# A change to a kernel

A Trainium2 kernel in Tile. Each change is traced through the code before it is run; then its result is given, and at the end why.

## The kernel

This version passes the check below.

~~~python
from contextlib import ExitStack
import concourse.bass as bass
import concourse.tile as tile
from concourse import mybir
from concourse.masks import make_identity
from concourse._compat import with_exitstack
F32 = mybir.dt.float32
F32R = mybir.dt.float32r
I32 = mybir.dt.int32
AF = mybir.ActivationFunctionType
ALU = mybir.AluOpType
AX = mybir.AxisListType
PSUM = bass.MemoryType.PSUM
B, N, D, S, DF = 4, 512, 256, 64, 1024
NT = N // 128
EPS = 1e-6
SCALE = 0.25
BIG = 1e30
def rowb(ap, n=128):
    return ap.unsqueeze(0).broadcast_to([n, ap.shape[-1]])
def raw(ap):
    return ap.bitcast(F32)
class Stream:
    def __init__(self, gen):
        self.gen, self.used, self.done = gen, 0.0, False
    def step(self):
        try:
            self.used += next(self.gen) or 1.0
        except StopIteration:
            self.done = True
def side_by_side(*streams):
    live = [[s, s.used, q] for s, q in streams if not s.done]
    while live:
        e = min(live, key=lambda e: (e[0].used - e[1]) / e[2])
        s, start, quota = e
        if s.used - start >= quota - 1e-6:
            live.remove(e)
            continue
        s.step()
        if s.done:
            live.remove(e)
def run(gen):
    for _ in gen:
        pass
@with_exitstack
def tile_pixart2(ctx: ExitStack, tc: tile.TileContext, a: dict, out: bass.AP):
    nc = tc.nc
    pe, dve, act, pool, sp = nc.tensor, nc.vector, nc.scalar, nc.gpsimd, nc.sync
    const = ctx.enter_context(tc.tile_pool(name="const", bufs=1))
    wts = ctx.enter_context(tc.tile_pool(name="wts", bufs=1))
    work = ctx.enter_context(tc.tile_pool(name="work", bufs=2))
    psum = ctx.enter_context(tc.tile_pool(name="psum", bufs=2, space=PSUM))
    dram = ctx.enter_context(tc.tile_pool(name="dram", bufs=2, space=bass.MemoryType.DRAM))
    def mm_bank(name):
        return psum.tile([128, 512], F32, name=name, tag="mm", bufs=3)
    ident = const.tile([128, 128], F32, name="ident")
    make_identity(nc, ident)
    mhalf = const.tile([128, 4], F32, name="mhalf")
    pool.memset(mhalf, -0.5)
    ones = const.tile([2, 64], F32R, name="ones")
    pool.memset(raw(ones), 1.0)
    x = [const.tile([128, NT, D], F32, name=f"x{b}") for b in range(B)]
    condT = const.tile([128, 2, B], F32, name="condT")
    siluT = const.tile([128, 2, B], F32, name="siluT")
    NQ = 3
    Qs = [const.tile([128, 2, 512], F32R, name=f"Qs{i}") for i in range(NQ)]
    Ks = [const.tile([128, 2, 512], F32R, name=f"Ks{i}") for i in range(NQ)]
    Vs = [const.tile([128, NT, 8, 48], F32, name=f"Vs{i}") for i in range(2)]
    Qx = const.tile([128, 2, 512], F32R, name="Qx")
    Kd = [dram.tile([B, 128, 8, 128], F32R, name=f"Kd{l}", bufs=1) for l in range(2)]
    Vd = [dram.tile([B, 128, 8, 48], F32, name=f"Vd{l}", bufs=1) for l in range(2)]
    L0 = dict(pre="L0_xcond_", mod="ada_w", modb="ada_b", qkv="qkv_w", qkvb="qkv_b", sp="sa_proj_w", spb="sa_proj_b",
              q="q_w", qb="q_b", kv="kv_w", kvb="kv_b", cp="ca_proj_w", cpb="ca_proj_b",
              f1="fc1_w", f1b="fc1_b", f2="fc2_w", f2b="fc2_b", lnctx=False, mask=True, gelu=AF.Gelu)
    L1 = dict(pre="L1_xcond_", mod="W_mod", modb="b_mod", qkv="W_qkv", qkvb="b_qkv", sp="W_proj", spb="b_proj",
              q="W_qc", qb="b_qc", kv="W_kvc", kvb="b_kvc", cp="W_cproj", cpb="b_cproj",
              f1="W_mlp1", f1b="b_mlp1", f2="W_mlp2", f2b="b_mlp2", lnctx=True, mask=False, gelu=AF.Gelu_apprx_tanh)
    LAY = (L0, L1)
    def inp(l, k):
        return a[LAY[l]["pre"] + LAY[l][k]]
    def split_into(wh, wl, src, ncol, eng_h, eng_l, nm):
        nk = wh.shape[1]
        if ncol <= 256:
            pieces = [(slice(c, c + 2), slice(0, ncol)) for c in range(0, nk, 2)]
        else:
            pieces = [(slice(c, c + 1), slice(f, min(ncol, f + 512))) for c in range(nk) for f in range(0, ncol, 512)]
        for i, (cs, fs) in enumerate(pieces):
            shape = [cs.stop - cs.start, fs.stop - fs.start]
            stg = work.tile([128] + shape, F32, name=f"stg{nm}{i}", tag="gt", bufs=3)
            sp.dma_start(out=stg, in_=src[:, cs, fs])
            eng_h.tensor_copy(wh[:, cs, fs], stg)
            eng_l.tensor_tensor(wl[:, cs, fs], stg, raw(wh[:, cs, fs]), ALU.subtract)
    def load_split(l, key, nk, ncol, eng_h, eng_l):
        wh = wts.tile([128, nk, ncol], F32R, name=f"{key}H{l}", tag=f"{key}H")
        wl = wts.tile([128, nk, ncol], F32R, name=f"{key}L{l}", tag=f"{key}L")
        split_into(wh, wl, inp(l, key).rearrange("(c p) f -> p c f", p=128), ncol, eng_h, eng_l, f"{key}{l}")
        return wh, wl
    def load_cols(l, key, n):
        t = wts.tile([128, n], F32, name=f"{key}c{l}", tag=f"{key}c")
        sp.dma_start(out=t, in_=inp(l, key).rearrange("(j p) -> p j", p=128))
        return t
    def load_row(l, key, lo, hi):
        t = wts.tile([128, hi - lo], F32, name=f"{key}r{l}", tag=f"{key}r")
        sp.dma_start(out=t, in_=rowb(inp(l, key)[lo:hi]))
        return t
    W = [dict(), dict()]
    def prods(out, lhs, rhs, start=True, stop=True):
        n = len(lhs)
        for i, ((lh, ll), (rh, rl)) in enumerate(zip(lhs, rhs)):
            pe.matmul(out=out, lhsT=lh, rhs=rh, start=start and i == 0, stop=False)
            pe.matmul(out=out, lhsT=lh, rhs=rl, start=False, stop=False)
            pe.matmul(out=out, lhsT=ll, rhs=rh, start=False, stop=stop and i == n - 1)
    def modulation(l):
        w = inp(l, "mod").rearrange("(c p) f -> p c f", p=128)
        mb = load_cols(l, "modb", 12)
        m = {}
        for name, i, plus in (("sh_a", 0, False), ("s1_a", 1, True), ("sh_m", 3, False), ("s1_m", 4, True)):
            wt = work.tile([128, 2, 256], F32, name=f"mw{l}{i}", tag="P", bufs=5)
            sp.dma_start(out=wt, in_=w[:, :, i * 256:(i + 1) * 256])
            t = wts.tile([128, 2, B], F32, name=f"{name}{l}", tag=f"{name}{l}")
            ps = mm_bank(f"modp{l}{i}")
            for j in range(2):
                for c in range(2):
                    pe.matmul(out=ps[:, j * 4:j * 4 + 4], lhsT=wt[:, c, j * 128:(j + 1) * 128], rhs=siluT[:, c, :],
                              start=c == 0, stop=c == 1)
            for j in range(2):
                if plus:
                    dve.tensor_scalar(t[:, j, :], ps[:, j * 4:j * 4 + 4], mb[:, 2 * i + j:2 * i + j + 1], 1.0, ALU.add, ALU.add)
                else:
                    dve.tensor_scalar(t[:, j, :], ps[:, j * 4:j * 4 + 4], mb[:, 2 * i + j:2 * i + j + 1], None, ALU.add)
            m[name] = t
        for name, i in (("g_a", 2), ("g_m", 5)):
            wt = work.tile([128, 2, 256], F32, name=f"mw{l}{i}", tag="P", bufs=5)
            sp.dma_start(out=wt, in_=w[:, :, i * 256:(i + 1) * 256])
            ps = mm_bank(f"modp{l}{i}")
            for c in range(2):
                pe.matmul(out=ps[0:B, 0:256], lhsT=siluT[:, c, :], rhs=wt[:, c, :], start=c == 0, stop=c == 1)
            bt = work.tile([B, 256], F32, name=f"mgb{l}{i}", tag="xn", bufs=3)
            sp.dma_start(out=bt, in_=rowb(inp(l, "modb")[i * 256:(i + 1) * 256], B))
            gt = work.tile([B, 256], F32, name=f"mg{l}{i}", tag="xn", bufs=3)
            dve.tensor_tensor(gt, ps[0:B, 0:256], bt, ALU.add)
            gd = dram.tile([B, 256], F32, name=f"{name}d{l}", tag=f"{name}d{l}", bufs=1)
            sp.dma_start(out=gd, in_=gt)
            m[name] = gd
        W[l]["m"] = m
    def ln_stats(xt, n, nm):
        st = work.tile([128, n, 6], F32, name=f"st{nm}", tag="st")
        mv = work.tile([128, n, 2], F32, name=f"mv{nm}", tag="mv")
        for t in range(n):
            dve.bn_stats(st[:, t, :], xt[:, t, :])
            dve.bn_aggr(mv[:, t, :], st[:, t, :])
        ve = work.tile([128, n], F32, name=f"ve{nm}", tag="ve")
        pool.tensor_scalar(ve, mv[:, :, 1], EPS, None, ALU.add)
        rs = work.tile([128, n], F32, name=f"rs{nm}", tag="rs")
        pool.tensor_tensor(rs, ve, mhalf[:, 0:n], ALU.pow)
        return mv, rs
    def new_T(nm):
        return work.tile([128, 2, 2, 512], F32R, name=f"T{nm}", tag="T", bufs=2)
    def ln_T(l, b, nm, sh, s1):
        mv, rs = ln_stats(x[b], NT, nm)
        yield
        pts = [mm_bank(f"lnp{nm}{c}") for c in range(2)]
        for t in range(NT):
            xn = work.tile([128, D], F32, name=f"xn{nm}{t}", tag="xn", bufs=3)
            dve.tensor_scalar(xn, x[b][:, t, :], mv[:, t, 0:1], rs[:, t:t + 1], ALU.subtract, ALU.mult)
            for c in range(2):
                pe.transpose(pts[c][:, t * 128:(t + 1) * 128], xn[:, c * 128:(c + 1) * 128], ident)
            yield
        T = new_T(nm)
        for c in range(2):
            if sh is None:
                act.copy(T[:, 0, c, :], pts[c])
                dve.tensor_tensor(T[:, 1, c, :], pts[c], raw(T[:, 0, c, :]), ALU.subtract)
            else:
                shc, s1c = sh[:, c, b:b + 1], s1[:, c, b:b + 1]
                act.activation(T[:, 0, c, :], pts[c], AF.Identity, bias=shc, scale=s1c)
                hm = work.tile([128, 512], F32, name=f"hm{nm}{c}", tag="gt", bufs=3)
                dve.tensor_scalar(hm, raw(T[:, 0, c, :]), shc, None, ALU.subtract)
                dve.scalar_tensor_tensor(T[:, 1, c, :], pts[c], s1c, hm, ALU.mult, ALU.subtract)
            yield
        yield T
    def tchunks(T, lo, hi):
        return [(T[:, 0, c, lo:hi], T[:, 1, c, lo:hi]) for c in range(2)]
    def wchunks(w, lo, hi):
        return [(w[0][:, c, lo:hi], w[1][:, c, lo:hi]) for c in range(w[0].shape[1])]
    def project_split(T, w, lo, bias, ncols, order, nm):
        ps = mm_bank(f"pr{nm}")
        prods(ps[:, :ncols], wchunks(w, lo, lo + 128), T)
        cmp = work.tile([128, 3, 512], F32R, name=f"cmp{nm}", tag="cmp", bufs=3)
        h, dup, lw = order
        act.activation(cmp[:, h, :ncols], ps[:, :ncols], AF.Identity, bias=bias)
        dve.scalar_tensor_tensor(cmp[:, lw, :ncols], ps[:, :ncols], bias, raw(cmp[:, h, :ncols]), ALU.add, ALU.subtract)
        dve.tensor_copy(cmp[:, dup, :ncols], raw(cmp[:, h, :ncols]))
        return cmp
    Q_ORD = (0, 2, 1)
    K_ORD = (0, 1, 2)
    class Job:
        pass
    def pre(job):
        l, b, nm = job.l, job.b, f"a{job.n}"
        m = W[l]["m"]
        for r in ln_T(l, b, nm, m["sh_a"], m["s1_a"]):
            job.T = r
            yield
        for t2 in range(2):
            ps = mm_bank(f"vp{nm}{t2}")
            for i in range(2):
                t = 2 * t2 + i
                prods(ps[:, i * 256:(i + 1) * 256], tchunks(job.T, t * 128, (t + 1) * 128), wchunks(W[l]["qkv"], 512, 768))
            for i in range(2):
                put_v(job.V[:, 2 * t2 + i], ps[:, i * 256:(i + 1) * 256], W[l]["bv"])
            yield 6
    def qk(job, j):
        l, nm = job.l, f"a{job.n}{j}"
        w, bc = W[l]["qkv"], W[l]["qkvbc"]
        T = tchunks(job.T, 0, 512)
        q = project_split(T, w, j * 128, bc[:, j:j + 1], 512, Q_ORD, f"q{nm}")
        yield 6
        k = project_split(T, w, 256 + j * 128, bc[:, 2 + j:3 + j], 512, K_ORD, f"k{nm}")
        yield 6
        job.qk[j] = (q, k)
    def stack(job, qd):
        n = (4 * job.n + qd) % NQ
        q, k = job.qk[qd // 2]
        to_stack(Qs[n], q, qd % 2)
        to_stack(Ks[n], k, qd % 2)
        job.QK[qd] = (Qs[n], Ks[n])
    def to_stack(dst, cmp, half):
        for hh in range(4):
            h8, r = half * 4 + hh, 64 * (hh % 2)
            sp.dma_start(out=raw(dst[r:r + 48, hh // 2, :]), in_=raw(cmp[16 * h8:16 * h8 + 16, :, :]))
    def put_v(dst, ps, bias):
        r = lambda ap: ap.rearrange("p (i u d) -> p i u d", u=2, d=16)
        o = bass.AP(tensor=dst.tensor, offset=dst.offset, ap=[dst.ap[0], (48, 8), (32, 2), (1, 16)])
        dve.tensor_tensor(o, r(ps), r(bias), ALU.add)
    def neg_max_rows(mx, Q, nm):
        mhl = work.tile([128, 4, 2, 4], F32R, name=f"mhl{nm}", tag="mhl")
        dve.tensor_copy(mhl[:, :, 0, :], mx)
        dve.tensor_tensor(mhl[:, :, 1, :], mx, raw(mhl[:, :, 0, :]), ALU.subtract)
        pm = mm_bank(f"pm{nm}")
        for qt in range(4):
            pe.transpose(pm[0:8, qt * 128:(qt + 1) * 128], raw(mhl[:, qt]).rearrange("p u h -> p (u h)"), ident)
        mr = work.tile([8, 512], F32R, name=f"mr{nm}", tag="gt", bufs=3)
        act.copy(mr, pm[0:8, :])
        for u in range(2):
            for par in range(2):
                r = 64 * par + 48 + u
                sp.dma_start(out=raw(Q[r:r + 1, :, :]), in_=raw(mr[u * 4 + par * 2:u * 4 + par * 2 + 2, :]))
    def self_pass1(job, qd):
        nm = f"s{job.n}_{qd}"
        Q, K = job.QK[qd]
        mx = work.tile([128, 4, 4], F32, name=f"mx{nm}", tag="mx")
        for i in range(2):
            for par in range(2):
                r = 64 * par
                for qt in range(4):
                    s = psum.tile([128, 512], F32, name=f"S{nm}{i}{par}{qt}", tag="S", bufs=2)
                    pe.matmul(out=s, lhsT=Q[r:r + 48, i, qt * 128:(qt + 1) * 128], rhs=K[r:r + 48, i, :], start=True, stop=True)
                    k = par * 2 + i
                    dve.tensor_reduce(mx[:, qt, k:k + 1], s, AX.X, ALU.max, negate=True)
                    yield 1
        neg_max_rows(mx, Q, nm)
        yield 1
    def normalize(pv, otok, qd, nm):
        oraw = work.tile([128, 512], F32, name=f"or{nm}", tag="oraw", bufs=2)
        act.copy(oraw, pv)
        pt = mm_bank(f"op{nm}")
        for qt in range(4):
            pe.transpose(pt[:, qt * 128:(qt + 1) * 128], oraw[:, qt * 128:(qt + 1) * 128], ident)
        rl = work.tile([128, 4, 2, 2], F32, name=f"rl{nm}", tag="rl")
        p0 = pt.ap[0] if hasattr(pt, "ap") else None
        lv = pt.rearrange("p (t i c) -> p t i c", t=4, i=2)
        for par in range(2):
            dve.reciprocal(rl[:, :, :, par], lv[:, :, :, 16 + 16 * par])
        ov = otok.rearrange("p t (q i u d) -> p t q i u d", q=4, i=2, u=2)
        for par in range(2):
            dve.tensor_tensor(ov[:, :, qd, :, par, :], lv[:, :, :, 48 * par:48 * par + 16],
                              rl[:, :, :, par].unsqueeze(3).broadcast_to([128, 4, 2, 16]), ALU.mult)
    def self_pass2(job, qd):
        nm = f"t{job.n}_{qd}"
        Q, K = job.QK[qd]
        pv = psum.tile([128, 512], F32, name=f"pv{nm}", tag="pv", bufs=1)
        for kt in range(4):
            P = []
            for g in range(4):
                i, par = g // 2, g % 2
                r = 64 * par
                st = psum.tile([128, 512], F32, name=f"ST{nm}{kt}{g}", tag="ST", bufs=2)
                pe.matmul(out=st, lhsT=K[r:r + 64, i, kt * 128:(kt + 1) * 128], rhs=Q[r:r + 64, i, :], start=True, stop=True)
                p = work.tile([128, 512], F32, name=f"P{nm}{kt}{g}", tag="P", bufs=5)
                act.activation(p, st, AF.Exp, scale=SCALE)
                P.append(p)
                yield 1
            for g in range(4):
                v = job.V[:, kt, 2 * qd + g // 2, 16 * (g % 2):16 * (g % 2) + 32]
                pe.matmul(out=pv[32 * g:32 * g + 32, :], lhsT=v, rhs=P[g], start=kt == 0, stop=kt == 3)
            yield 4
        normalize(pv, job.otok, qd, nm)
        yield 1
    def tok_T(otok, nm):
        pts = [mm_bank(f"tp{nm}{c}") for c in range(2)]
        T = new_T(nm)
        for c in range(2):
            for t in range(NT):
                pe.transpose(pts[c][:, t * 128:(t + 1) * 128], otok[:, t, c * 128:(c + 1) * 128], ident)
            act.copy(T[:, 0, c, :], pts[c])
            dve.tensor_tensor(T[:, 1, c, :], pts[c], raw(T[:, 0, c, :]), ALU.subtract)
        return T
    def add_gated(ps, b, t, bias, gate, nm):
        tmp = work.tile([128, 2, D], F32, name=f"gt{nm}", tag="gt", bufs=3)
        dve.tensor_tensor(tmp, ps.rearrange("p (t d) -> p t d", t=2), bias.unsqueeze(1).broadcast_to([128, 2, D]), ALU.add)
        pool.tensor_tensor(tmp, tmp, gate.unsqueeze(1).broadcast_to([128, 2, D]), ALU.mult)
        pool.tensor_tensor(x[b][:, t:t + 2, :], x[b][:, t:t + 2, :], tmp, ALU.add)
    def gate_row(l, name, b, nm):
        g = work.tile([128, D], F32, name=f"{name}{nm}", tag=name, bufs=1)
        sp.dma_start(out=g, in_=W[l]["m"][name][b:b + 1, :].broadcast_to([128, D]))
        return g
    def post(job):
        l, b, nm = job.l, job.b, f"p{job.n}"
        w, m = W[l], W[l]["m"]
        last = l == 0 and b == B - 1
        g_a = gate_row(l, "g_a", b, nm)
        g_m = gate_row(l, "g_m", b, nm)
        Kc = work.tile([128, 8, 128], F32R, name=f"Kc{nm}", tag="Kc", bufs=1)
        sp.dma_start(out=raw(Kc), in_=raw(Kd[l][b]))
        Vc = work.tile([128, 8, 48], F32, name=f"Vc{nm}", tag="Vc", bufs=1)
        sp.dma_start(out=Vc, in_=Vd[l][b])
        T = tok_T(job.otok, f"o{nm}")
        yield 2
        for t in range(0, NT, 2):
            ps = mm_bank(f"sp{nm}{t}")
            for i in range(2):
                prods(ps[:, i * 256:(i + 1) * 256], tchunks(T, (t + i) * 128, (t + i + 1) * 128), wchunks(w["sp"], 0, D))
            add_gated(ps, b, t, w["spbr"], g_a, f"{nm}{t}")
            yield 6
        if last:
            load_sp(l + 1)
        for r in ln_T(l, b, f"c{nm}", None, None):
            T = r
            yield
        for t in range(0, NT, 2):
            pool.tensor_tensor(x[b][:, t:t + 2, :], x[b][:, t:t + 2, :],
                               w["cpbr"].unsqueeze(1).broadcast_to([128, 2, D]), ALU.add)
        job.otok = work.tile([128, NT, D], F32, name=f"oc{nm}", tag="otok", bufs=2)
        for j in range(2):
            cmp = project_split(tchunks(T, 0, 512), w["q"], j * 128, w["qbc"][:, j:j + 1], 512, Q_ORD, f"qc{nm}{j}")
            yield 6
            for half in range(2):
                qd = 2 * j + half
                cn = f"{nm}{qd}"
                Q = Qx
                to_stack(Q, cmp, half)
                for par in range(2):
                    r = 64 * par + 48
                    sp.dma_start(out=raw(Q[r:r + 2, :, :]), in_=raw(Ks[0][52:54, :, :]))
                mx = work.tile([128, 4, 4], F32, name=f"mx{cn}", tag="mx")
                for i in range(2):
                    s = mm_bank(f"cS{cn}{i}")
                    for qt in range(4):
                        pe.matmul(out=s[:, qt * 128:(qt + 1) * 128], lhsT=Q[:, i, qt * 128:(qt + 1) * 128],
                                  rhs=Kc[:, 2 * qd + i, :], start=True, stop=True)
                    dve.tensor_reduce(mx[:, :, i::2], s.rearrange("p (t u k) -> p t u k", t=4, u=2), AX.X, ALU.max, negate=True)
                    yield 2
                neg_max_rows(mx, Q, cn)
                yield 1
                pv = mm_bank(f"pv{cn}")
                P = []
                for i in range(2):
                    st = psum.tile([128, 512], F32, name=f"cT{cn}{i}", tag="ST", bufs=2)
                    pe.matmul(out=st, lhsT=Kc[:, 2 * qd + i, :], rhs=Q[:, i, :], start=True, stop=True)
                    p = work.tile([128, 512], F32, name=f"cP{cn}{i}", tag="P", bufs=5)
                    if LAY[l]["mask"]:
                        act.activation(p, st, AF.Exp, bias=mbias[:, b:b + 1], scale=SCALE)
                    else:
                        act.activation(p, st, AF.Exp, scale=SCALE)
                    P.append(p)
                for g in range(4):
                    i, par = g // 2, g % 2
                    r = 64 * par
                    pe.matmul(out=pv[32 * g:32 * g + 32, :], lhsT=Vc[r:r + 64, 2 * qd + i, 16 * par:16 * par + 32],
                              rhs=P[i][r:r + 64, :], start=True, stop=True)
                yield 6
                normalize(pv, job.otok, qd, cn)
                yield 1
        if last:
            load_q(l + 1)
        T = tok_T(job.otok, f"x{nm}")
        yield 2
        for t in range(0, NT, 2):
            ps = mm_bank(f"cp{nm}{t}")
            for i in range(2):
                prods(ps[:, i * 256:(i + 1) * 256], tchunks(T, (t + i) * 128, (t + i + 1) * 128), wchunks(w["cp"], 0, D))
            xv = x[b][:, t:t + 2, :]
            dve.tensor_tensor(xv, ps.rearrange("p (t d) -> p t d", t=2), xv, ALU.add)
            yield 6
        if last:
            load_cp(l + 1)
        for r in ln_T(l, b, f"m{nm}", m["sh_m"], m["s1_m"]):
            T = r
            yield
        for hf in range(2):
            G = work.tile([128, 8, 256], F32, name=f"G{nm}{hf}", tag="G", bufs=1)
            for f2 in range(4):
                ps = mm_bank(f"f1{nm}{hf}{f2}")
                for i in range(2):
                    f = 2 * f2 + i
                    prods(ps[:, i * 256:(i + 1) * 256], wchunks(w["f1"], f * 128, (f + 1) * 128), tchunks(T, hf * 256, (hf + 1) * 256))
                for i in range(2):
                    f = 2 * f2 + i
                    act.activation(G[:, f, :], ps[:, i * 256:(i + 1) * 256], AF.Identity, bias=w["f1bc"][:, f:f + 1])
                yield 6
            if last and hf == 1:
                load_f1(l + 1)
            act.activation(G, G, LAY[l]["gelu"])
            ps = mm_bank(f"f2{nm}{hf}")
            for f2 in range(4):
                fs = slice(2 * f2, 2 * f2 + 2)
                H = work.tile([128, 2, 256], F32R, name=f"H{nm}{hf}{f2}", tag="H", bufs=2)
                L = work.tile([128, 2, 256], F32R, name=f"L{nm}{hf}{f2}", tag="L", bufs=2)
                dve.tensor_copy(H, G[:, fs, :])
                pool.tensor_tensor(L, G[:, fs, :], raw(H), ALU.subtract)
                for i in range(2):
                    prods(ps[:, i * 256:(i + 1) * 256],
                          [(H[:, u, i * 128:(i + 1) * 128], L[:, u, i * 128:(i + 1) * 128]) for u in range(2)],
                          [(w["f2"][0][:, 2 * f2 + u, :], w["f2"][1][:, 2 * f2 + u, :]) for u in range(2)],
                          start=f2 == 0 and i == 0, stop=f2 == 3 and i == 1)
                yield 6
            add_gated(ps, b, 2 * hf, w["f2br"], g_m, f"{nm}f{hf}")
            if l == 1:
                sp.dma_start(out=out[b].rearrange("(t p) d -> p t d", p=128)[:, 2 * hf:2 * hf + 2, :], in_=x[b][:, 2 * hf:2 * hf + 2, :])
            yield 1
        if last:
            load_f2(l + 1)
    mbias = const.tile([128, B], F32, name="mbias")
    def cross_prep(l):
        nm = f"k{l}"
        kt = work.tile([128, 2, 2, 512], F32R, name=f"kvT{l}", tag="G", bufs=1)
        kh, kl = kt[:, 0], kt[:, 1]
        split_into(kh, kl, inp(l, "kv").rearrange("(c p) f -> p c f", p=128), 512, dve, pool, f"kv{l}")
        kvw = (kh, kl)
        kvbc = load_cols(l, "kvb", 4)
        bvc = work.tile([128, D], F32, name=f"bvc{l}", tag="xn", bufs=3)
        sp.dma_start(out=bvc, in_=rowb(inp(l, "kvb")[256:512]))
        yield
        ct = work.tile([128, 2, D], F32, name=f"ctx{l}", tag="gt", bufs=3)
        cv = a["ctx_1024"].rearrange("(i b) s d -> i b s d", b=2)
        for i in range(2):
            for bb in range(2):
                sp.dma_start(out=ct[64 * bb:64 * bb + 64, i, :], in_=cv[i, bb])
        if LAY[l]["lnctx"]:
            mv, rs = ln_stats(ct, 2, nm)
            for i in range(2):
                pool.tensor_scalar(ct[:, i, :], ct[:, i, :], mv[:, i, 0:1], rs[:, i:i + 1], ALU.subtract, ALU.mult)
        T = new_T(nm)
        Td = T.rearrange("p h c (b u s) -> p h c b u s", b=B, u=2)
        for c in range(2):
            ps = mm_bank(f"ctp{nm}{c}")
            for i in range(2):
                pe.transpose(ps[:, i * 128:(i + 1) * 128], ct[:, i, c * 128:(c + 1) * 128], ident)
            pd = ps[:, 0:256].rearrange("p (b s) -> p b s", b=B)
            for u in range(2):
                act.copy(Td[:, 0, c, :, u, :], pd)
                dve.tensor_tensor(Td[:, 1, c, :, u, :], pd, raw(Td[:, 0, c, :, u, :]), ALU.subtract)
        yield
        tk = [(Td[:, 0, c, :, 0, :], Td[:, 1, c, :, 0, :]) for c in range(2)]
        for j in range(2):
            cmp = project_split(tk, kvw, j * 128, kvbc[:, j:j + 1], 256, K_ORD, f"kc{nm}{j}")
            for hh in range(8):
                r = 64 * (hh % 2)
                p = 4 * j + hh // 2
                src = raw(cmp[16 * hh:16 * hh + 16, :, 0:256]).rearrange("p g (b s) -> p g b s", b=B)
                for b in range(B):
                    sp.dma_start(out=raw(Kd[l][b, r:r + 48, p, r:r + 64]), in_=src[:, :, b, :])
            yield
        for b in range(B):
            ps = mm_bank(f"vcp{nm}{b}")
            prods(ps[:, 0:256], [(T[:, 0, c, b * 128:(b + 1) * 128], T[:, 1, c, b * 128:(b + 1) * 128]) for c in range(2)],
                  wchunks(kvw, 256, 512))
            vt = work.tile([128, 8, 48], F32, name=f"vt{nm}{b}", tag="Vc", bufs=1)
            pool.memset(vt[:, :, 16:32], 1.0)
            put_v(vt, ps[:, 0:256], bvc)
            sp.dma_start(out=Vd[l][b], in_=vt)
            yield
        if LAY[l]["mask"]:
            for par in range(2):
                r = 64 * par + 50
                for b in range(B):
                    sp.dma_start(out=raw(Kd[l][b, r:r + 1, :, 64 * par:64 * par + 64]),
                                 in_=raw(mrow[:, b * S:(b + 1) * S]).unsqueeze(1).broadcast_to([1, 8, S]))
    def load_layer(l):
        w = W[l]
        w["qkv"] = load_split(l, "qkv", 2, 768, dve, pool)
        w["qkvbc"] = load_cols(l, "qkvb", 6)
        w["bv"] = load_row(l, "qkvb", 512, 768)
    def load_sp(l):
        W[l]["sp"] = load_split(l, "sp", 2, D, dve, pool)
        W[l]["spbr"] = load_row(l, "spb", 0, D)
    def load_q(l):
        W[l]["q"] = load_split(l, "q", 2, D, dve, pool)
        W[l]["qbc"] = load_cols(l, "qb", 2)
    def load_cp(l):
        W[l]["cp"] = load_split(l, "cp", 2, D, dve, pool)
        W[l]["cpbr"] = load_row(l, "cpb", 0, D)
    def load_f1(l):
        W[l]["f1"] = load_split(l, "f1", 2, DF, dve, pool)
        W[l]["f1bc"] = load_cols(l, "f1b", 8)
    def load_f2(l):
        W[l]["f2"] = load_split(l, "f2", 8, D, dve, pool)
        W[l]["f2br"] = load_row(l, "f2b", 0, D)
    sp.dma_start(out=x[0], in_=a["x"][0].rearrange("(t p) d -> p t d", p=128))
    for c in range(2):
        sp.dma_start(out=condT[:, c, :], in_=a["cond_1024"][:, c * 128:(c + 1) * 128].rearrange("b p -> p b"))
    act.activation(siluT, condT, AF.Silu)
    modulation(0)
    load_layer(0)
    for b in range(1, B):
        sp.dma_start(out=x[b], in_=a["x"][b].rearrange("(t p) d -> p t d", p=128))
    o1 = raw(ones[0:1, :]).unsqueeze(1).broadcast_to([1, 16, 64])
    o2 = raw(ones).unsqueeze(1).broadcast_to([2, 16, 64])
    Kinit = work.tile([128, 8, 128], F32R, name="Kinit", tag="Kc", bufs=1)
    pool.memset(raw(Kinit), 0.0)
    for par in range(2):
        sp.dma_start(out=raw(Kinit[64 * par + 48:64 * par + 50, :, 64 * par:64 * par + 64]), in_=o2[:, 0:8, :])
    for t in Qs + [Qx]:
        pool.memset(raw(t), 0.0)
        for par in range(2):
            sp.dma_start(out=raw(t[64 * par + 50:64 * par + 51, :, :]), in_=o1)
    for t in Ks:
        pool.memset(raw(t), 0.0)
        for par in range(2):
            sp.dma_start(out=raw(t[64 * par + 48:64 * par + 50, :, :]), in_=o2)
    for t in Vs:
        pool.memset(t[:, :, :, 16:32], 1.0)
    for l in range(2):
        for b in range(B):
            sp.dma_start(out=raw(Kd[l][b]), in_=raw(Kinit))
    mu = work.tile([1, B * S], I32, name="mu", tag="xn", bufs=3)
    mrow = const.tile([1, B * S], F32R, name="mrow")
    msk = a["mask_BxS2_bf0"]
    sp.dma_start(out=mu, in_=msk.rearrange("b s -> (b s)").unsqueeze(0))
    pool.tensor_scalar(mrow, mu, -BIG, None, ALU.mult)
    mc = const.tile([128, B], I32, name="mc")
    for u in range(2):
        sp.dma_start(out=mc[64 * u:64 * u + 64, :], in_=msk.rearrange("b s -> s b"))
    pool.tensor_scalar(mbias, mc, -3e38, None, ALU.mult)
    jobs = []
    for n in range(2 * B):
        j = Job()
        j.n, j.l, j.b = n, n // B, n % B
        j.V = Vs[n % 2]
        j.QK, j.qk = {}, {}
        jobs.append(j)
    def prepare():
        load_sp(0)
        yield
        yield from cross_prep(0)
        load_q(0)
        load_cp(0)
        yield
        load_f1(0)
        yield
        load_f2(0)
        modulation(1)
        yield from cross_prep(1)
    def quad(s):
        return jobs[s // 4], s % 4
    NS = 4 * len(jobs)
    QUOTA = 33.0
    for _ in pre(jobs[0]):
        pass
    for j in range(2):
        run(qk(jobs[0], j))
        if j == 0:
            stack(jobs[0], 0)
            stack(jobs[0], 1)
            run(self_pass1(jobs[0], 0))
    head = Stream(prepare())
    bg = None
    for s in range(NS):
        n, u = s // 4, s % 4
        job = jobs[n]
        if u == 0:
            job.otok = work.tile([128, NT, D], F32, name=f"ot{n}", tag="otok", bufs=2)
            if n:
                bg = Stream(post(jobs[n - 1]))
        parts = [(Stream(self_pass2(job, u)), 33.0)]
        if s + 2 < NS:
            stack(*quad(s + 2))
        if s + 1 < NS:
            parts.append((Stream(self_pass1(*quad(s + 1))), 17.0))
        if n == 0:
            parts.append((head, 4.0 if u < 3 else 1e9))
        if bg:
            parts.append((bg, QUOTA if u < 3 else 1e9))
        if n + 1 < len(jobs):
            nxt = jobs[n + 1]
            if u == 0:
                if n + 1 == B:
                    load_layer(1)
                parts.append((Stream(pre(nxt)), 20.0))
            if u == 1:
                parts.append((Stream(qk(nxt, 0)), 12.0))
            if u == 3:
                parts.append((Stream(qk(nxt, 1)), 12.0))
        side_by_side(*parts)
        for st, _ in parts:
            if st is not head and st is not bg:
                while not st.done:
                    st.step()
    last = Stream(post(jobs[-1]))
    while not last.done:
        last.step()
_INS = None
_OUTS = [((4, 512, 256), "float32")]
def kernel(**inputs):
    import numpy as _np
    import concourse.bacc as _bacc
    import concourse.tile as _tile
    from concourse import mybir as _mybir
    from concourse.bass_utils import run_bass_kernel_spmd as _run
    nc = _bacc.Bacc("TRN2", target_bir_lowering=False, num_devices=1)
    arrays, args = {}, {}
    for name, v in inputs.items():
        v = _np.ascontiguousarray(v)
        if v.dtype.kind == "b":
            wide = _np.zeros(v.shape + (4,), _np.uint8)
            wide[..., 0] = v.view(_np.uint8)
            v = wide.view(_np.int32)[..., 0]
        arrays[f"in_{name}_dram"] = v
        args[name] = nc.dram_tensor(f"in_{name}_dram", v.shape, _mybir.dt.from_np(v.dtype), kind="ExternalInput").ap()
    outs = []
    for i, (shape, dtype) in enumerate(_OUTS):
        dt = _mybir.dt.from_np(_np.dtype(dtype))
        outs.append(nc.dram_tensor(f"out_{i}_dram", shape, dt, kind="ExternalOutput").ap())
    with _tile.TileContext(nc, schedule_with_timeline_sim=True) as tc:
        tile_pixart2(tc, args, outs[0])
    r = _run(nc, [arrays], core_ids=[0])
    return r.results[0]["out_0_dram"]
~~~

## The check

Each version is built for the chip and then run in the instruction-level simulator with its race detector on. The run must end, and the outputs must be finite and agree with the reference within bounds. A version can fail by a data race, a semaphore race, a deadlock, NaN or inf, wrong values, a read of memory that it has not written, or a refusal by the build. The simulator fills memory that was never written with NaN and refuses most reads of bytes that still belong to an earlier tile. Tile gives a tile its slot at its first write; tiles of one tag take their slots in the order in which the code first writes them, while other ready work may be reordered; a deadlock over slots is found when the kernel is built. The race detector takes semaphore waits and drains, with what follows from them, as order. Queue order serves between TensorE's matmuls and transposes, except in the row-tile case below; on another engine it does not order a compute instruction's write after an earlier compute instruction's read, whatever the distance. It also counts as data races, when nothing orders them, two engines on one PSUM bank and 32-partition quadrant, reads included; two matmuls from different row tiles of one tiling mode into one bank and quadrant; and two Pool instructions in which different Q7 cores both read or both write the same 16 partitions, the cores being counted from each operand's start partition. A wait on an engine's compute instruction covers its earlier compute instructions. Most reads of SBUF or PSUM bytes last written under another tensor's name are refused, padding included.

## Change 1, to the kernel above

~~~diff
--- before.py
+++ after.py
@@ -57,16 +57,13 @@
     make_identity(nc, ident)
     mhalf = const.tile([128, 4], F32, name="mhalf")
     pool.memset(mhalf, -0.5)
-    ones = const.tile([2, 64], F32R, name="ones")
-    pool.memset(raw(ones), 1.0)
     x = [const.tile([128, NT, D], F32, name=f"x{b}") for b in range(B)]
     condT = const.tile([128, 2, B], F32, name="condT")
     siluT = const.tile([128, 2, B], F32, name="siluT")
     NQ = 3
     Qs = [const.tile([128, 2, 512], F32R, name=f"Qs{i}") for i in range(NQ)]
     Ks = [const.tile([128, 2, 512], F32R, name=f"Ks{i}") for i in range(NQ)]
-    Vs = [const.tile([128, NT, 8, 48], F32, name=f"Vs{i}") for i in range(2)]
-    Qx = const.tile([128, 2, 512], F32R, name="Qx")
+    Qx = [const.tile([128, 2, 512], F32R, name=f"Qx{i}") for i in range(2)]
     Kd = [dram.tile([B, 128, 8, 128], F32R, name=f"Kd{l}", bufs=1) for l in range(2)]
     Vd = [dram.tile([B, 128, 8, 48], F32, name=f"Vd{l}", bufs=1) for l in range(2)]
     L0 = dict(pre="L0_xcond_", mod="ada_w", modb="ada_b", qkv="qkv_w", qkvb="qkv_b", sp="sa_proj_w", spb="sa_proj_b",
@@ -86,7 +83,7 @@
             pieces = [(slice(c, c + 1), slice(f, min(ncol, f + 512))) for c in range(nk) for f in range(0, ncol, 512)]
         for i, (cs, fs) in enumerate(pieces):
             shape = [cs.stop - cs.start, fs.stop - fs.start]
-            stg = work.tile([128] + shape, F32, name=f"stg{nm}{i}", tag="gt", bufs=3)
+            stg = work.tile([128] + shape, F32, name=f"stg{nm}{i}", tag="gt", bufs=2)
             sp.dma_start(out=stg, in_=src[:, cs, fs])
             eng_h.tensor_copy(wh[:, cs, fs], stg)
             eng_l.tensor_tensor(wl[:, cs, fs], stg, raw(wh[:, cs, fs]), ALU.subtract)
@@ -174,7 +171,7 @@
             else:
                 shc, s1c = sh[:, c, b:b + 1], s1[:, c, b:b + 1]
                 act.activation(T[:, 0, c, :], pts[c], AF.Identity, bias=shc, scale=s1c)
-                hm = work.tile([128, 512], F32, name=f"hm{nm}{c}", tag="gt", bufs=3)
+                hm = work.tile([128, 512], F32, name=f"hm{nm}{c}", tag="gt", bufs=2)
                 dve.tensor_scalar(hm, raw(T[:, 0, c, :]), shc, None, ALU.subtract)
                 dve.scalar_tensor_tensor(T[:, 1, c, :], pts[c], s1c, hm, ALU.mult, ALU.subtract)
             yield
@@ -183,17 +180,13 @@
         return [(T[:, 0, c, lo:hi], T[:, 1, c, lo:hi]) for c in range(2)]
     def wchunks(w, lo, hi):
         return [(w[0][:, c, lo:hi], w[1][:, c, lo:hi]) for c in range(w[0].shape[1])]
-    def project_split(T, w, lo, bias, ncols, order, nm):
+    def project_split(T, w, lo, bias, ncols, nm):
         ps = mm_bank(f"pr{nm}")
         prods(ps[:, :ncols], wchunks(w, lo, lo + 128), T)
-        cmp = work.tile([128, 3, 512], F32R, name=f"cmp{nm}", tag="cmp", bufs=3)
-        h, dup, lw = order
-        act.activation(cmp[:, h, :ncols], ps[:, :ncols], AF.Identity, bias=bias)
-        dve.scalar_tensor_tensor(cmp[:, lw, :ncols], ps[:, :ncols], bias, raw(cmp[:, h, :ncols]), ALU.add, ALU.subtract)
-        dve.tensor_copy(cmp[:, dup, :ncols], raw(cmp[:, h, :ncols]))
+        cmp = work.tile([128, 2, 512], F32R, name=f"cmp{nm}", tag="cmp", bufs=2)
+        act.activation(cmp[:, 0, :ncols], ps[:, :ncols], AF.Identity, bias=bias)
+        dve.scalar_tensor_tensor(cmp[:, 1, :ncols], ps[:, :ncols], bias, raw(cmp[:, 0, :ncols]), ALU.add, ALU.subtract)
         return cmp
-    Q_ORD = (0, 2, 1)
-    K_ORD = (0, 1, 2)
     class Job:
         pass
     def pre(job):
@@ -208,27 +201,39 @@
                 t = 2 * t2 + i
                 prods(ps[:, i * 256:(i + 1) * 256], tchunks(job.T, t * 128, (t + 1) * 128), wchunks(W[l]["qkv"], 512, 768))
             for i in range(2):
-                put_v(job.V[:, 2 * t2 + i], ps[:, i * 256:(i + 1) * 256], W[l]["bv"])
+                v = work.tile([128, 8, 48], F32, name=f"V{nm}{2 * t2 + i}", tag="V", bufs=8)
+                pool.memset(v[:, :, 16:32], 1.0)
+                put_v(v, ps[:, i * 256:(i + 1) * 256], W[l]["bv"])
+                job.V.append(v)
             yield 6
     def qk(job, j):
         l, nm = job.l, f"a{job.n}{j}"
         w, bc = W[l]["qkv"], W[l]["qkvbc"]
         T = tchunks(job.T, 0, 512)
-        q = project_split(T, w, j * 128, bc[:, j:j + 1], 512, Q_ORD, f"q{nm}")
+        if j == 0:
+            job.qd = dram.tile([256, 3, 512], F32R, name=f"qd{job.n}", tag="qd", bufs=2)
+            job.kd = dram.tile([256, 3, 512], F32R, name=f"kd{job.n}", tag="kd", bufs=2)
+        put_rows(job.qd, project_split(T, w, j * 128, bc[:, j:j + 1], 512, f"q{nm}"), j, True)
         yield 6
-        k = project_split(T, w, 256 + j * 128, bc[:, 2 + j:3 + j], 512, K_ORD, f"k{nm}")
+        put_rows(job.kd, project_split(T, w, 256 + j * 128, bc[:, 2 + j:3 + j], 512, f"k{nm}"), j, False)
         yield 6
-        job.qk[j] = (q, k)
     def stack(job, qd):
         n = (4 * job.n + qd) % NQ
-        q, k = job.qk[qd // 2]
-        to_stack(Qs[n], q, qd % 2)
-        to_stack(Ks[n], k, qd % 2)
+        to_stack(Qs[n], job.qd, qd)
+        to_stack(Ks[n], job.kd, qd)
         job.QK[qd] = (Qs[n], Ks[n])
-    def to_stack(dst, cmp, half):
-        for hh in range(4):
-            h8, r = half * 4 + hh, 64 * (hh % 2)
-            sp.dma_start(out=raw(dst[r:r + 48, hh // 2, :]), in_=raw(cmp[16 * h8:16 * h8 + 16, :, :]))
+    def put_rows(dst, cmp, j, is_q, n=512):
+        d = dst[128 * j:128 * j + 128]
+        if is_q:
+            sp.dma_start(out=raw(d[:, 0:2, :]), in_=raw(cmp[:, :, 0:n]))
+            sp.dma_start(out=raw(d[:, 2, :]), in_=raw(cmp[:, 0, 0:n]))
+        else:
+            sp.dma_start(out=raw(d[:, 0:2, :]), in_=raw(cmp[:, 0, 0:n]).unsqueeze(1).broadcast_to([128, 2, n]))
+            sp.dma_start(out=raw(d[:, 2, :]), in_=raw(cmp[:, 1, 0:n]))
+    def to_stack(dst, src, qd):
+        v = src.rearrange("(q i p r) g n -> q p (r g) i n", q=4, i=2, p=2)
+        for par in range(2):
+            sp.dma_start(out=raw(dst[64 * par:64 * par + 48, :, :]), in_=raw(v[qd, par]))
     def put_v(dst, ps, bias):
         r = lambda ap: ap.rearrange("p (i u d) -> p i u d", u=2, d=16)
         o = bass.AP(tensor=dst.tensor, offset=dst.offset, ap=[dst.ap[0], (48, 8), (32, 2), (1, 16)])
@@ -240,7 +245,7 @@
         pm = mm_bank(f"pm{nm}")
         for qt in range(4):
             pe.transpose(pm[0:8, qt * 128:(qt + 1) * 128], raw(mhl[:, qt]).rearrange("p u h -> p (u h)"), ident)
-        mr = work.tile([8, 512], F32R, name=f"mr{nm}", tag="gt", bufs=3)
+        mr = work.tile([8, 512], F32R, name=f"mr{nm}", tag="gt", bufs=2)
         act.copy(mr, pm[0:8, :])
         for u in range(2):
             for par in range(2):
@@ -292,7 +297,7 @@
                 P.append(p)
                 yield 1
             for g in range(4):
-                v = job.V[:, kt, 2 * qd + g // 2, 16 * (g % 2):16 * (g % 2) + 32]
+                v = job.V[kt][:, 2 * qd + g // 2, 16 * (g % 2):16 * (g % 2) + 32]
                 pe.matmul(out=pv[32 * g:32 * g + 32, :], lhsT=v, rhs=P[g], start=kt == 0, stop=kt == 3)
             yield 4
         normalize(pv, job.otok, qd, nm)
@@ -307,7 +312,7 @@
             dve.tensor_tensor(T[:, 1, c, :], pts[c], raw(T[:, 0, c, :]), ALU.subtract)
         return T
     def add_gated(ps, b, t, bias, gate, nm):
-        tmp = work.tile([128, 2, D], F32, name=f"gt{nm}", tag="gt", bufs=3)
+        tmp = work.tile([128, 2, D], F32, name=f"gt{nm}", tag="gt", bufs=2)
         dve.tensor_tensor(tmp, ps.rearrange("p (t d) -> p t d", t=2), bias.unsqueeze(1).broadcast_to([128, 2, D]), ALU.add)
         pool.tensor_tensor(tmp, tmp, gate.unsqueeze(1).broadcast_to([128, 2, D]), ALU.mult)
         pool.tensor_tensor(x[b][:, t:t + 2, :], x[b][:, t:t + 2, :], tmp, ALU.add)
@@ -342,46 +347,57 @@
             pool.tensor_tensor(x[b][:, t:t + 2, :], x[b][:, t:t + 2, :],
                                w["cpbr"].unsqueeze(1).broadcast_to([128, 2, D]), ALU.add)
         job.otok = work.tile([128, NT, D], F32, name=f"oc{nm}", tag="otok", bufs=2)
+        def stackx(qd):
+            Q = Qx[qd % 2]
+            to_stack(Q, xd, qd)
+            for par in range(2):
+                sp.dma_start(out=raw(Q[64 * par + 48:64 * par + 50, :, :]), in_=raw(Ks[0][52:54, :, :]))
+        def xpass1(qd):
+            cn, Q = f"{nm}{qd}", Qx[qd % 2]
+            mx = work.tile([128, 4, 4], F32, name=f"mx{cn}", tag="mx")
+            for i in range(2):
+                s = mm_bank(f"cS{cn}{i}")
+                for qt in range(4):
+                    pe.matmul(out=s[:, qt * 128:(qt + 1) * 128], lhsT=Q[:, i, qt * 128:(qt + 1) * 128],
+                              rhs=Kc[:, 2 * qd + i, :], start=True, stop=True)
+                dve.tensor_reduce(mx[:, :, i::2], s.rearrange("p (t u k) -> p t u k", t=4, u=2), AX.X, ALU.max, negate=True)
+                yield 2
+            neg_max_rows(mx, Q, cn)
+            yield 1
+        def xpass2(qd):
+            cn, Q = f"{nm}{qd}", Qx[qd % 2]
+            P = []
+            for i in range(2):
+                st = psum.tile([128, 512], F32, name=f"cT{cn}{i}", tag="ST", bufs=2)
+                pe.matmul(out=st, lhsT=Kc[:, 2 * qd + i, :], rhs=Q[:, i, :], start=True, stop=True)
+                p = work.tile([128, 512], F32, name=f"cP{cn}{i}", tag="P", bufs=5)
+                if LAY[l]["mask"]:
+                    act.activation(p, st, AF.Exp, bias=mbias[:, b:b + 1], scale=SCALE)
+                else:
+                    act.activation(p, st, AF.Exp, scale=SCALE)
+                P.append(p)
+                yield 1
+            pv = mm_bank(f"pv{cn}")
+            for g in range(4):
+                i, par = g // 2, g % 2
+                r = 64 * par
+                pe.matmul(out=pv[32 * g:32 * g + 32, :], lhsT=Vc[r:r + 64, 2 * qd + i, 16 * par:16 * par + 32],
+                          rhs=P[i][r:r + 64, :], start=True, stop=True)
+            yield 4
+            normalize(pv, job.otok, qd, cn)
+            yield 1
+        xd = dram.tile([256, 3, 512], F32R, name=f"xd{nm}", tag="xd", bufs=1)
         for j in range(2):
-            cmp = project_split(tchunks(T, 0, 512), w["q"], j * 128, w["qbc"][:, j:j + 1], 512, Q_ORD, f"qc{nm}{j}")
+            put_rows(xd, project_split(tchunks(T, 0, 512), w["q"], j * 128, w["qbc"][:, j:j + 1], 512, f"qc{nm}{j}"), j, True)
             yield 6
-            for half in range(2):
-                qd = 2 * j + half
-                cn = f"{nm}{qd}"
-                Q = Qx
-                to_stack(Q, cmp, half)
-                for par in range(2):
-                    r = 64 * par + 48
-                    sp.dma_start(out=raw(Q[r:r + 2, :, :]), in_=raw(Ks[0][52:54, :, :]))
-                mx = work.tile([128, 4, 4], F32, name=f"mx{cn}", tag="mx")
-                for i in range(2):
-                    s = mm_bank(f"cS{cn}{i}")
-                    for qt in range(4):
-                        pe.matmul(out=s[:, qt * 128:(qt + 1) * 128], lhsT=Q[:, i, qt * 128:(qt + 1) * 128],
-                                  rhs=Kc[:, 2 * qd + i, :], start=True, stop=True)
-                    dve.tensor_reduce(mx[:, :, i::2], s.rearrange("p (t u k) -> p t u k", t=4, u=2), AX.X, ALU.max, negate=True)
-                    yield 2
-                neg_max_rows(mx, Q, cn)
-                yield 1
-                pv = mm_bank(f"pv{cn}")
-                P = []
-                for i in range(2):
-                    st = psum.tile([128, 512], F32, name=f"cT{cn}{i}", tag="ST", bufs=2)
-                    pe.matmul(out=st, lhsT=Kc[:, 2 * qd + i, :], rhs=Q[:, i, :], start=True, stop=True)
-                    p = work.tile([128, 512], F32, name=f"cP{cn}{i}", tag="P", bufs=5)
-                    if LAY[l]["mask"]:
-                        act.activation(p, st, AF.Exp, bias=mbias[:, b:b + 1], scale=SCALE)
-                    else:
-                        act.activation(p, st, AF.Exp, scale=SCALE)
-                    P.append(p)
-                for g in range(4):
-                    i, par = g // 2, g % 2
-                    r = 64 * par
-                    pe.matmul(out=pv[32 * g:32 * g + 32, :], lhsT=Vc[r:r + 64, 2 * qd + i, 16 * par:16 * par + 32],
-                              rhs=P[i][r:r + 64, :], start=True, stop=True)
-                yield 6
-                normalize(pv, job.otok, qd, cn)
-                yield 1
+        for j in range(2):
+            for qd in (2 * j, 2 * j + 1):
+                if qd >= 2:
+                    yield from xpass2(qd - 2)
+                stackx(qd)
+                yield from xpass1(qd)
+        for qd in (2, 3):
+            yield from xpass2(qd)
         if last:
             load_q(l + 1)
         T = tok_T(job.otok, f"x{nm}")
@@ -442,7 +458,7 @@
         bvc = work.tile([128, D], F32, name=f"bvc{l}", tag="xn", bufs=3)
         sp.dma_start(out=bvc, in_=rowb(inp(l, "kvb")[256:512]))
         yield
-        ct = work.tile([128, 2, D], F32, name=f"ctx{l}", tag="gt", bufs=3)
+        ct = work.tile([128, 2, D], F32, name=f"ctx{l}", tag="gt", bufs=2)
         cv = a["ctx_1024"].rearrange("(i b) s d -> i b s d", b=2)
         for i in range(2):
             for bb in range(2):
@@ -462,15 +478,11 @@
                 act.copy(Td[:, 0, c, :, u, :], pd)
                 dve.tensor_tensor(Td[:, 1, c, :, u, :], pd, raw(Td[:, 0, c, :, u, :]), ALU.subtract)
         yield
+        kr = dram.tile([256, 3, 256], F32R, name=f"kr{l}", tag="kr", bufs=1)
         tk = [(Td[:, 0, c, :, 0, :], Td[:, 1, c, :, 0, :]) for c in range(2)]
         for j in range(2):
-            cmp = project_split(tk, kvw, j * 128, kvbc[:, j:j + 1], 256, K_ORD, f"kc{nm}{j}")
-            for hh in range(8):
-                r = 64 * (hh % 2)
-                p = 4 * j + hh // 2
-                src = raw(cmp[16 * hh:16 * hh + 16, :, 0:256]).rearrange("p g (b s) -> p g b s", b=B)
-                for b in range(B):
-                    sp.dma_start(out=raw(Kd[l][b, r:r + 48, p, r:r + 64]), in_=src[:, :, b, :])
+            cmp = project_split(tk, kvw, j * 128, kvbc[:, j:j + 1], 256, f"kc{nm}{j}")
+            put_rows(kr, cmp, j, False, 256)
             yield
         for b in range(B):
             ps = mm_bank(f"vcp{nm}{b}")
@@ -481,12 +493,16 @@
             put_v(vt, ps[:, 0:256], bvc)
             sp.dma_start(out=Vd[l][b], in_=vt)
             yield
-        if LAY[l]["mask"]:
-            for par in range(2):
-                r = 64 * par + 50
-                for b in range(B):
-                    sp.dma_start(out=raw(Kd[l][b, r:r + 1, :, 64 * par:64 * par + 64]),
+        kv = kr.rearrange("(i p r) g (b s) -> p b (r g) i s", i=8, p=2, b=B)
+        for par in range(2):
+            cs = slice(64 * par, 64 * par + 64)
+            for b in range(B):
+                r = 64 * par
+                sp.dma_start(out=raw(Kd[l][b, r:r + 48, :, cs]), in_=raw(kv[par, b]))
+                if LAY[l]["mask"]:
+                    sp.dma_start(out=raw(Kd[l][b, r + 50:r + 51, :, cs]),
                                  in_=raw(mrow[:, b * S:(b + 1) * S]).unsqueeze(1).broadcast_to([1, 8, S]))
+                yield
     def load_layer(l):
         w = W[l]
         w["qkv"] = load_split(l, "qkv", 2, 768, dve, pool)
@@ -515,22 +531,20 @@
     load_layer(0)
     for b in range(1, B):
         sp.dma_start(out=x[b], in_=a["x"][b].rearrange("(t p) d -> p t d", p=128))
-    o1 = raw(ones[0:1, :]).unsqueeze(1).broadcast_to([1, 16, 64])
-    o2 = raw(ones).unsqueeze(1).broadcast_to([2, 16, 64])
+    ones = work.tile([2, 8, 128], F32R, name="ones", tag="otok", bufs=2)
+    pool.memset(raw(ones), 1.0)
+    o2 = raw(ones).rearrange("p a b -> p (a b)").rearrange("p (i n) -> p i n", i=2)
+    for t in Qs + Qx + Ks:
+        pool.memset(raw(t), 0.0)
+        for par in range(2):
+            if any(t is k for k in Ks):
+                sp.dma_start(out=raw(t[64 * par + 48:64 * par + 50, :, :]), in_=o2)
+            else:
+                sp.dma_start(out=raw(t[64 * par + 50:64 * par + 51, :, :]), in_=o2[0:1])
     Kinit = work.tile([128, 8, 128], F32R, name="Kinit", tag="Kc", bufs=1)
     pool.memset(raw(Kinit), 0.0)
     for par in range(2):
-        sp.dma_start(out=raw(Kinit[64 * par + 48:64 * par + 50, :, 64 * par:64 * par + 64]), in_=o2[:, 0:8, :])
-    for t in Qs + [Qx]:
-        pool.memset(raw(t), 0.0)
-        for par in range(2):
-            sp.dma_start(out=raw(t[64 * par + 50:64 * par + 51, :, :]), in_=o1)
-    for t in Ks:
-        pool.memset(raw(t), 0.0)
-        for par in range(2):
-            sp.dma_start(out=raw(t[64 * par + 48:64 * par + 50, :, :]), in_=o2)
-    for t in Vs:
-        pool.memset(t[:, :, :, 16:32], 1.0)
+        sp.dma_start(out=raw(Kinit[64 * par + 48:64 * par + 50, :, 64 * par:64 * par + 64]), in_=raw(ones)[:, :, 0:64])
     for l in range(2):
         for b in range(B):
             sp.dma_start(out=raw(Kd[l][b]), in_=raw(Kinit))
@@ -547,7 +561,7 @@
     for n in range(2 * B):
         j = Job()
         j.n, j.l, j.b = n, n // B, n % B
-        j.V = Vs[n % 2]
+        j.V = []
         j.QK, j.qk = {}, {}
         jobs.append(j)
     def prepare():
~~~

### Trace

1. Hunks in order.
 - The `const` tile `ones` and the two `Vs` go. `Qx` becomes a list of two.
 - Every user of tag `gt` goes from bufs=3 to 2: `stg`, `hm`, `mr`, `tmp`, `ct`.
 - `project_split` writes `cmp` as [128,2,512] in two slots (was [128,3,512] in three).
 - `pre` writes V into tag `V`, bufs=8, one tile per token block.
 - `qk` writes DRAM tiles `qd`/`kd` (bufs=2) through `put_rows`, and `to_stack` reads them back through a rearranged view.
 - `post` is split into `stackx`, `xpass1` and `xpass2` over DRAM tile `xd` and two Qx.
 - `cross_prep` writes DRAM `kr` and copies it to `Kd`, with eight more yields.
 - Setup makes `ones` under tag `otok` and initialises Qs, Qx and Ks in one loop before `Kinit`.

2. Does the group order survive? The old Q order (0,2,1) put h, l, h in groups 0, 1, 2; the old K order put h, h, l. Now `put_rows` with `is_q` copies `cmp[:, :, 0:n]` (h, l) to groups 0:2 and `cmp[:, 0, 0:n]` (h) to group 2. Otherwise it broadcasts h over 0:2 and puts l in 2. The products h·h, l·h, h·l are the same. Both sides of each DMA are `raw`, so there is no cast on the SP queue.

3. Do the rows land where they did? In `to_stack`, row = 64q + 32i + 16p + r, and `(r g)` merges strides 1536 and 512×3, so v[qd,par] is [48,2,512], stack row 3r+g. The old copy read `cmp[16*h8:...]`, three groups per partition, with i=hh//2 and par=hh%2: also row 3r+g. For qd=3, par=1, i=1: row 192+32+16=240, the last head. The destination takes its 48 partitions from dim 0. The indices agree.

4. Is `qd` read before it is written? Quads 0 and 1 use rows 0..127 (j=0), and quads 2 and 3 use rows 128..255. At the start, `qk(jobs[0], 0)` precedes `stack(jobs[0], 0)` and `stack(jobs[0], 1)`; j=1 comes before s=0, which stacks quad 2. For job 1, qk j=0 runs in s=1 and stack of its quad 0 in s=2; j=1 runs in s=3 and stack of quad 2 at s=4. Writes come first. Job n+2's tiles are first written after job n's last stack at s=4n+1. The Trainium skill's DMA page says two DMAs on one queue are not ordered and a dependent one needs the completion semaphore. These are Tile DRAM tiles read under their own names, like `Kd`, so Tile places that wait.

5. `kr`: view "(i p r) g (b s)" with i=8, p=2 gives row 32i+16p+r. The old code used p=4*j+hh//2 and partition 16*hh within block j, hence row 128j+16hh+r, the same. kv[par,b] is [48,8,64], matching `Kd[l][b, r:r+48, :, cs]`. Both j writes precede the view's reads. The mask row r+50 lies outside r..r+47. The rest of Kd still comes from `Kinit`. In s=0..2 the head gets 4 units each, and in s=3 it gets 1e9, so it finishes before `post(jobs[0])` is made at s=4.

6. V: `pool.memset(v[:, :, 16:32])`, then `put_v` writes 0:16 and 32:48, so all 48 columns are written. `put_v` is already called with a whole tile (`vt`). Eight slots hold jobs n and n+1; job n+2's tiles begin in step 4(n+1), after job n's pass 2. The new `job.V[kt]` index matches append order 2*t2+i = 0,1,2,3.

7. Qx double buffer by hand: stackx(0), xpass1(0), stackx(1), xpass1(1), xpass2(0), stackx(2) into Qx[0], xpass1(2), xpass2(1), stackx(3) into Qx[1], xpass1(3), xpass2(2), xpass2(3). Each Q is read by its pass 2 before being overwritten. Rows 48:50 are cleared from `Ks[0][52:54]`, which is memset to 0 and never touched by stacks (0:48, 64:112) or by the ones (48:50, 112:114). Row 50 of both Qx gets 1 through `o2[0:1]`, shape [1,2,512]. All other rows are zeroed, so the K=128 matmul reads no NaN.

8. `ones` in tag `otok`: [2,8,128] is 4096 bytes per partition, equal to [128,4,256]. Its readers are all in setup: Ks rows, Qs/Qx row 50 and `Kinit` (raw(ones)[:, :, 0:64], shape [2,8,64]). Then ot0, ot1, oc0 follow in order. ot0 is last read in `tok_T` at the start of post, and oc0's first write is in xpass2(0), so two slots suffice.

9. Can tag `P` deadlock? self_pass2 holds four tiles before its pv matmuls, and xpass2 now yields between its two, so six may be asked of five slots. Trial: sp0, sp1, x0, sp2, x1, sp3. sp3 needs a slot. sp0's only reader is the g=0 pv matmul, which needs sp0 and V but not sp3; it is ready and may go ahead of the blocked activation. The slot frees. x0 is freed by the matmul into the `mm` bank `pv`, whose slot waits only for banks written earlier in the code. No circle closes.

10. Could two `ln_T` now overlap, each holding two of three `mm` banks? post spends 2+6+6=14 of 33 before its first ln_T (fraction 0.42), while pre's ln_T is through its bank work at 7 of 20 (0.35). The cross part still costs 12+4·12=60, so the third ln_T of post starts at 96, in s with u=2 or 3, where pre does not run. In s=3 the head and later bg, with 1e9, go first. No overlap.

11. gt at two slots: each tile's readers follow its write with no other gt tile between that they wait on; `ct` is fully read by its transposes before the next yield. `cmp` at two: both DMAs follow at once. SBUF: −12288 (Vs), +12288 (V), +4096 (Qx), −10240 (cmp), −2048 (gt): it shrinks. PSUM remains 3+2+2+1 = 8 banks. xpass2's pv matmuls use different row tiles but write quadrant g each, so no bank-and-quadrant conflict arises between them. The new Pool operands all start at partition 0.

12. Forecast: no fault found. The riskiest new access is the P tile taken while six are wanted, closed by the independence of `pe.matmul(out=pv[32 * g:32 * g + 32, :], lhsT=v, rhs=P[g]` from the later tiles. Next is the DRAM round trip, closed by Tile's tracking of `qd`, `kd`, `xd` and `kr`. A pass is expected.

Verdict before the run: it passes the check (chance of passing: 83 in 100).

### Result

The version passed the check.

## Why change 1 passed

A near version was refused by the build:

~~~text
ValueError: Not enough space for pool "work" with 99.375 kb per partition, max_allocated=0 in MemoryType.SB. There was 97.75 kb per partition left
  Pool allocated at kernel.py:51
  line 650, in kernel: tile_pixart2(tc, args, outs[0])
~~~

From that version to this one (the hunks that bear on the fault; 6 others are left out):

~~~diff
--- before.py
+++ after.py
@@ -84,5 +84,5 @@
         for i, (cs, fs) in enumerate(pieces):
             shape = [cs.stop - cs.start, fs.stop - fs.start]
-            stg = work.tile([128] + shape, F32, name=f"stg{nm}{i}", tag="gt", bufs=3)
+            stg = work.tile([128] + shape, F32, name=f"stg{nm}{i}", tag="gt", bufs=2)
             sp.dma_start(out=stg, in_=src[:, cs, fs])
             eng_h.tensor_copy(wh[:, cs, fs], stg)
@@ -172,5 +172,5 @@
                 shc, s1c = sh[:, c, b:b + 1], s1[:, c, b:b + 1]
                 act.activation(T[:, 0, c, :], pts[c], AF.Identity, bias=shc, scale=s1c)
-                hm = work.tile([128, 512], F32, name=f"hm{nm}{c}", tag="gt", bufs=3)
+                hm = work.tile([128, 512], F32, name=f"hm{nm}{c}", tag="gt", bufs=2)
                 dve.tensor_scalar(hm, raw(T[:, 0, c, :]), shc, None, ALU.subtract)
                 dve.scalar_tensor_tensor(T[:, 1, c, :], pts[c], s1c, hm, ALU.mult, ALU.subtract)
@@ -184,5 +184,5 @@
         ps = mm_bank(f"pr{nm}")
         prods(ps[:, :ncols], wchunks(w, lo, lo + 128), T)
-        cmp = work.tile([128, 2, 512], F32R, name=f"cmp{nm}", tag="cmp", bufs=4)
+        cmp = work.tile([128, 2, 512], F32R, name=f"cmp{nm}", tag="cmp", bufs=2)
         act.activation(cmp[:, 0, :ncols], ps[:, :ncols], AF.Identity, bias=bias)
         dve.scalar_tensor_tensor(cmp[:, 1, :ncols], ps[:, :ncols], bias, raw(cmp[:, 0, :ncols]), ALU.add, ALU.subtract)
@@ -211,34 +211,33 @@
         w, bc = W[l]["qkv"], W[l]["qkvbc"]
         T = tchunks(job.T, 0, 512)
-        q = project_split(T, w, j * 128, bc[:, j:j + 1], 512, f"q{nm}")
+        if j == 0:
+            job.qd = dram.tile([256, 3, 512], F32R, name=f"qd{job.n}", tag="qd", bufs=2)
+            job.kd = dram.tile([256, 3, 512], F32R, name=f"kd{job.n}", tag="kd", bufs=2)
+        put_rows(job.qd, project_split(T, w, j * 128, bc[:, j:j + 1], 512, f"q{nm}"), j, True)
         yield 6
-        k = project_split(T, w, 256 + j * 128, bc[:, 2 + j:3 + j], 512, f"k{nm}")
+        put_rows(job.kd, project_split(T, w, 256 + j * 128, bc[:, 2 + j:3 + j], 512, f"k{nm}"), j, False)
         yield 6
-        job.qk[j] = (q, k)
     def stack(job, qd):
         n = (4 * job.n + qd) % NQ
-        q, k = job.qk[qd // 2]
-        to_stack(Qs[n], q, qd % 2, True)
-        to_stack(Ks[n], k, qd % 2, False)
+        to_stack(Qs[n], job.qd, qd)
+        to_stack(Ks[n], job.kd, qd)
         job.QK[qd] = (Qs[n], Ks[n])
-    def four(cmp, h8, is_q, lo, n):
-        src = raw(cmp[16 * h8:16 * h8 + 16, :, lo:lo + n])
+    def put_rows(dst, cmp, j, is_q, n=512):
+        d = dst[128 * j:128 * j + 128]
         if is_q:
-            return src.unsqueeze(1).broadcast_to([16, 2, 2, n])
-        return src.unsqueeze(2).broadcast_to([16, 2, 2, n])
-    def to_stack(dst, cmp, half, is_q):
-        for hh in range(4):
-            r = 64 * (hh % 2)
-            sp.dma_start(out=raw(dst[r:r + 64, hh // 2, :]), in_=four(cmp, half * 4 + hh, is_q, 0, 512))
-    def rows4(t, r, n):
-        return t[r:r + 4 * n - 3:4]
+            sp.dma_start(out=raw(d[:, 0:2, :]), in_=raw(cmp[:, :, 0:n]))
+            sp.dma_start(out=raw(d[:, 2, :]), in_=raw(cmp[:, 0, 0:n]))
+        else:
+            sp.dma_start(out=raw(d[:, 0:2, :]), in_=raw(cmp[:, 0, 0:n]).unsqueeze(1).broadcast_to([128, 2, n]))
+            sp.dma_start(out=raw(d[:, 2, :]), in_=raw(cmp[:, 1, 0:n]))
+    def to_stack(dst, src, qd):
+        v = src.rearrange("(q i p r) g n -> q p (r g) i n", q=4, i=2, p=2)
+        for par in range(2):
+            sp.dma_start(out=raw(dst[64 * par:64 * par + 48, :, :]), in_=raw(v[qd, par]))
     def put_v(dst, ps, bias):
         r = lambda ap: ap.rearrange("p (i u d) -> p i u d", u=2, d=16)
         o = bass.AP(tensor=dst.tensor, offset=dst.offset, ap=[dst.ap[0], (48, 8), (32, 2), (1, 16)])
         dve.tensor_tensor(o, r(ps), r(bias), ALU.add)
-    def neg_max_rows(mx, Q, K, nm):
-        if K is not None:
-            for par in range(2):
-                sp.dma_start(out=raw(rows4(K, 64 * par + 59, 2)), in_=ones_d)
+    def neg_max_rows(mx, Q, nm):
         mhl = work.tile([128, 4, 2, 4], F32R, name=f"mhl{nm}", tag="mhl")
         dve.tensor_copy(mhl[:, :, 0, :], mx)
@@ -247,9 +246,9 @@
         for qt in range(4):
             pe.transpose(pm[0:8, qt * 128:(qt + 1) * 128], raw(mhl[:, qt]).rearrange("p u h -> p (u h)"), ident)
-        mr = work.tile([8, 512], F32R, name=f"mr{nm}", tag="gt", bufs=3)
+        mr = work.tile([8, 512], F32R, name=f"mr{nm}", tag="gt", bufs=2)
         act.copy(mr, pm[0:8, :])
         for u in range(2):
             for par in range(2):
-                r = 64 * par + 59 + 4 * u
+                r = 64 * par + 48 + u
                 sp.dma_start(out=raw(Q[r:r + 1, :, :]), in_=raw(mr[u * 4 + par * 2:u * 4 + par * 2 + 2, :]))
     def self_pass1(job, qd):
@@ -314,5 +313,5 @@
         return T
     def add_gated(ps, b, t, bias, gate, nm):
-        tmp = work.tile([128, 2, D], F32, name=f"gt{nm}", tag="gt", bufs=3)
+        tmp = work.tile([128, 2, D], F32, name=f"gt{nm}", tag="gt", bufs=2)
         dve.tensor_tensor(tmp, ps.rearrange("p (t d) -> p t d", t=2), bias.unsqueeze(1).broadcast_to([128, 2, D]), ALU.add)
         pool.tensor_tensor(tmp, tmp, gate.unsqueeze(1).broadcast_to([128, 2, D]), ALU.mult)
@@ -388,8 +387,9 @@
             normalize(pv, job.otok, qd, cn)
             yield 1
-        cmps = []
+        xd = dram.tile([256, 3, 512], F32R, name=f"xd{nm}", tag="xd", bufs=1)
         for j in range(2):
-            cmps.append(project_split(tchunks(T, 0, 512), w["q"], j * 128, w["qbc"][:, j:j + 1], 512, f"qc{nm}{j}"))
+            put_rows(xd, project_split(tchunks(T, 0, 512), w["q"], j * 128, w["qbc"][:, j:j + 1], 512, f"qc{nm}{j}"), j, True)
             yield 6
+        for j in range(2):
             for qd in (2 * j, 2 * j + 1):
                 if qd >= 2:
@@ -459,5 +459,5 @@
         sp.dma_start(out=bvc, in_=rowb(inp(l, "kvb")[256:512]))
         yield
-        ct = work.tile([128, 2, D], F32, name=f"ctx{l}", tag="gt", bufs=3)
+        ct = work.tile([128, 2, D], F32, name=f"ctx{l}", tag="gt", bufs=2)
         cv = a["ctx_1024"].rearrange("(i b) s d -> i b s d", b=2)
         for i in range(2):
~~~

It holds because the kernel fits, with space to spare. The message decides the rule: the `work` pool may not exceed what earlier pools leave per partition. The near version asked 99.375 kb against 97.75, 1.625 kb too much, and got no program.

The lines that differ in that pool are `tag="cmp", bufs=4`, now `bufs=2`, and `tag="gt"` with `bufs=3`, now `bufs=2`. A `cmp` tile of [128, 2, 512] takes 4096 bytes, so two slots return 8 kb; a `gt` slot is 2048 bytes, so 2 kb. That leaves 89.375 kb, and adding up the printed tags gives the same. No printed line between the two versions touches `const` or `wts`; if the six hunks left out do not either, about 8.375 kb stay free.

Two `cmp` slots suffice only because of `put_rows`: `qk` sends each `cmp` to the DRAM tiles `job.qd` and `job.kd` at once, and `post` to `xd`, so nothing is kept for later `stack` or `stackx` calls. The near version held `job.qk[j] = (q, k)` and `cmps` alive.

Reads come back through `src.rearrange("(q i p r) g n -> q p (r g) i n", q=4, i=2, p=2)`, after their writes in code order and under the same tile names; Tile places those waits.

On a chip. No chip run of this version is shown, and a pass in the simulator leaves that open.

The trace in hindsight. The forecast was right. Step 11 decided it: cmp −10240, gt −2048, Vs and V cancelling at 12288, Qx +4096, a net fall of 8192 bytes before the small `ones` tile is counted. Steps 3 to 5 close the DRAM round trip.

Step 10 is false in "the third ln_T of post starts at 96": `post` calls `ln_T` twice, so it is the second. The 96 recounts: 14+8+60+2+12.

Step 12 ranks slots of tag `P` as the riskiest place, while the near version failed on pool space. The pass settles that the build found no slot cycle in `P`, `mm`, `otok`, `gt` or `cmp`, and that the simulator met no unordered access to `qd`, `kd`, `xd` or `kr`.

To carry over. When a change alters tile shapes and `bufs` across pools, add up bytes per partition for each tag against the space left, and check that each buffer whose slots were cut is consumed early enough for the smaller count.
